# A change to a kernel

A Trainium2 kernel in raw Bass. Each change is traced through the code before it is run; then its result is given, and at the end why.

## The inputs

From the reference program:

~~~python
kernel_name = 'mk_gnn_preln_d1_gnn_r8_1a0c58'
_drawn_inputs = setup_inputs
def setup_inputs(seed: int=0):
    np.random.seed(seed)
    _w = jnp.asarray
    def _rec_inputs():
        import jax
        import jax.numpy as jnp
        _gk = jax.random.key(seed)
        x = -0.0003713 + 1 * jax.random.normal(jax.random.fold_in(_gk, 1), (12500, 128), jnp.float32)
        _s = jax.random.randint(jax.random.fold_in(_gk, 2), (100000,), 0, 12500, jnp.int32)
        _d = jax.random.randint(jax.random.fold_in(_gk, 3), (100000,), 0, 12500, jnp.int32)
        _loop = jnp.arange(12500, dtype=jnp.int32)
        src = jnp.concatenate([_s, _d, _loop])
        dst = jnp.concatenate([_d, _s, _loop])
        _o = jnp.argsort(dst, stable=True)
        src = src[_o]
        dst = dst[_o]
        return (x, src, dst)
    x, src, dst = _rec_inputs()
    def _L0_gnn_setup():
        import jax, jax.numpy as jnp
        import numpy as np
        N_NODES = 12500
        N_EDGES = 75000
        H = 128
        NUM_STEPS = 5
        key = jax.random.key(seed)
        ks = jax.random.split(key, 8)
        s = 0.05
        return {'x': jax.random.normal(ks[0], (N_NODES, H), dtype=jnp.float32), 'edge_index': jax.random.randint(ks[1], (2, N_EDGES), 0, N_NODES, dtype=jnp.int64), 'W_msg': jax.random.normal(ks[2], (H, H), dtype=jnp.float32) * s, 'b_msg': jax.random.normal(ks[3], (H,), dtype=jnp.float32) * s, 'W_ih': jax.random.normal(ks[4], (3 * H, H), dtype=jnp.float32) * s, 'W_hh': jax.random.normal(ks[5], (3 * H, H), dtype=jnp.float32) * s, 'b_ih': jax.random.normal(ks[6], (3 * H,), dtype=jnp.float32) * s, 'b_hh': jax.random.normal(ks[7], (3 * H,), dtype=jnp.float32) * s}
    _L0_gnn_all = _L0_gnn_setup()
    _L0_gnn_in = {k: v for k, v in _L0_gnn_all.items() if k in ('W_msg', 'b_msg', 'W_ih', 'W_hh', 'b_ih', 'b_hh')}
    del _L0_gnn_all
    return {'x': x, 'src': src, 'dst': dst, 'L0_gnn_W_msg': _L0_gnn_in['W_msg'], 'L0_gnn_b_msg': _L0_gnn_in['b_msg'], 'L0_gnn_W_ih': _L0_gnn_in['W_ih'], 'L0_gnn_W_hh': _L0_gnn_in['W_hh'], 'L0_gnn_b_ih': _L0_gnn_in['b_ih'], 'L0_gnn_b_hh': _L0_gnn_in['b_hh']}
def setup_inputs(seed=0):
    import zlib
    import numpy as np
    out = dict(_drawn_inputs(seed))
    spreads = {}
    factors = {}
    for name, (base, spread) in spreads.items():
        noise = np.random.default_rng([zlib.crc32(name.encode()), seed]).standard_normal(out[name].shape)
        drawn = base * np.exp(spread * noise) if base else spread * noise
        out[name] = jnp.asarray(drawn.astype(out[name].dtype))
    for name, factor in factors.items():
        out[name] = (out[name] * factor).astype(out[name].dtype)
    return out
~~~

## The kernel

This version passes the check below. Parts that the changes do not touch are left out, as marked.

~~~python
from contextlib import ExitStack
import concourse.bass as bass
from concourse import mybir
ALU = mybir.AluOpType
ACT = mybir.ActivationFunctionType
AX_X = mybir.AxisListType.X
F32 = mybir.dt.float32
F16 = mybir.dt.float16
BF16 = mybir.dt.bfloat16
F8 = mybir.dt.float8e4
F8W = mybir.dt.float8e5
I32 = mybir.dt.int32
U16 = mybir.dt.uint16
U8 = mybir.dt.uint8
P = 128
STEPS = 5
CHUNK = 512
GROUP = 4
# ... lines 19 to 21 left out
SCALE = 2048.0
HOT = 16.0
ONE8 = 56
EPS = 1e-5
SC_HALF = 8
# ... lines 27 to 30 left out
def build_fast(nc, ctx, flag_out, x, src, dst, W_msg, b_msg, W_ih, W_hh, b_ih, b_hh, out):
    N, H = x.shape
    E = src.shape[0]
    assert H == P
    NCH = -(-N // CHUNK)
    NPAD = NCH * CHUNK
    WIN = P
    HALF = CHUNK // 2
    NKEY = -(-N // HALF)
    NWIN = 4 * NCH
    assert WIN < N - (NCH - 1) * CHUNK < HALF and NKEY == 2 * NCH - 1
    K = E // (P - 3)
# ... lines 43 to 45 left out
    N1 = T1 * P
    C1 = N1 // CHUNK
    assert C1 * CHUNK == N1 and N1 < N
    GJ = 5
    GK = T1 // GJ
# ... lines 51 to 53 left out
    WLEN = 1216
# ... lines 55 to 58 left out
    K2 = 656
# ... lines 60 to 74 left out
    NT = -(-N // P)
# ... lines 76 to 88 left out
    def sem(name):
        return ctx.enter_context(nc.semaphore("fast_" + name))
# ... lines 91 to 94 left out
    with ExitStack() as mem:
        def sb(name, shape, dt):
            return mem.enter_context(nc.sbuf_tensor("f_" + name, shape, dt))
# ... lines 98 to 102 left out
        ps_deg = psum("ps_deg", [P, CHUNK], F32)
        ps_m = psum("ps_m", [P, CHUNK], F32)
# ... lines 105 to 112 left out
        hT = sb("hT", [P, NPAD], F32)
# ... lines 114 to 119 left out
        OH = ring[:, AW + RING * SET * P:AW + 2 * RING * SET * P].bitcast(F16)
        xbuf = ring[:, 0:NT * P].bitcast(F32).rearrange("p (t k) -> p t k", k=P)
# ... lines 122 to 134 left out
        dfull = work[:, 0:K + 2]
        blk = work[:, K + 2:2 * K + 2]
        dwin = work[:, 2 * K + 2:2 * K + 2 + WLEN]
        at = 2 * K + 2 + WLEN
        junk = work[:, at:at + K // 2].bitcast(BF16)
# ... lines 140 to 189 left out
        late = sb("late", [P, GK * P + GK * P // 2], I32)
        locT = late[:, 0:GK * P].bitcast(F32)
        codeT = late[:, GK * P:GK * P + GK * P // 2].bitcast(F16)
# ... lines 193 to 197 left out
        fill = late[:, GK * P:GK * P + T2C]
        slots = sb("slots", [P, 2 * K2], I32)
        pos_i = slots[:, 0:K2]
        rec = slots[:, K2:2 * K2]
        iota_h = sb("iota_h", [P, CHUNK], F16)
        iota_f = sb("iota_f", [P, P], F32)
        part_i = sb("part_i", [P, 1], I32)
        part_f = sb("part_f", [P, 1], F32)
        ident = sb("ident", [P, P], F32)
# ... lines 207 to 213 stand in the diff
        even_h = sb("even_h", [P, P], F16)
        upto_h = sb("upto_h", [P, P], F16)
        rows_h = sb("rows_h", [P, NKEY - 1 + P], F16)
# ... lines 217 to 225 left out
        nodeq = sb("nodeq", [P, GK + 1], F32)
        gs = sb("gs", [P, GK + 1], F32)
        gc = sb("gc", [P, GK + 1], F32)
        gidx = sb("gidx", [P, GK], I32)
        small = sb("small", [P, 16], F32)
        smalli = sb("smalli", [P, 4], I32)
# ... lines 232 to 237 stand in the diff
        bias_c = sb("bias_c", [P, 3], F32)
        deg = sb("deg", [P, CHUNK], F32)
        zeros_h = deg[:, 0:CHUNK // 2].bitcast(F16)
# ... lines 241 to 246 left out
        x_loaded = [sem("x_loaded_0"), sem("x_loaded_1")]
# ... lines 248 to 252 left out
        firsts_ready = sem("firsts_ready")
        pe_search = sem("pe_search")
        dve_search = sem("dve_search")
        blk_loaded = sem("blk_loaded")
        dwin_loaded = sem("dwin_loaded")
# ... lines 258 to 262 left out
        hots_ready = sem("hots_ready")
        columns_counted = sem("columns_counted")
        columns_ready = sem("columns_ready")
# ... lines 266 to 275 stand in the diff
        lnT_ready = sem("lnT_ready")
        lnT_copied = sem("lnT_copied")
        ln_stored = sem("ln_stored")
# ... lines 279 to 312 left out
        deg2_done = step_sem("deg2_done", "var_ready")
        deg_summed_up = step_sem("deg_summed_up", "std_ready")
# ... lines 315 to 343 left out
        X_PIECES = [[dense_piece(x, 0, T1)], other_pieces(x)]
# ... lines 345 to 348 left out
        LN_HALF = [(0, T1), (T1, NT)]
# ... lines 350 to 400 left out
        def _(sp):
            sp.wait_ge(pads_ready, 3)
            sp.dma_start(dfull[0:ROWS, 0:K], dst.rearrange("(p k) -> p k", k=K)).then_inc(dst_loaded, 16)
            sp.dma_start(dfull[0:ROWS - 1, K:K + 2], dst.rearrange("(p k) -> p k", k=K)[1:ROWS, 0:2]).then_inc(dst_loaded, 16)
# ... lines 405 to 411 left out
            for half in range(2):
                for rows, tile in X_PIECES[half]:
                    sp.dma_start(tile, rows).then_inc(x_loaded[half], 16)
            sp.dma_start(rec_dram.rearrange("(p t) o -> p (t o)", p=P)[:, 0:T2C], fill).then_inc(rec_filled, 16)
            sp.wait_ge(consts_ready, 1)
            for first, last in ((0, N1), (NT * P, 2 * NPAD)):
                rows = (last - first) // P
                sp.dma_start(hrows[first:last, :].rearrange("(p r) k -> p r k", p=P),
                             zeros_h[:, 0:2 * H].unsqueeze(1).to_broadcast([P, rows, 2 * H])).then_inc(zeros_stored, 16)
            sp.wait_ge(hi_ready, 2)
            sp.wait_ge(lo_ready, 2)
            sp.dma_start(hrows[N1:NT * P, :].rearrange("(t p) k -> p t k", p=P), lnrow).then_inc(ln_stored, 16)
# ... lines 424 to 432 left out
            for a in range(4):
                sp.wait_ge(scattered[a], 16 * 8 * ((K2 // 8 - a + 3) // 4))
# ... lines 435 to 442 left out
            with sp.If(fast > 0):
# ... lines 444 to 447 left out
                def load_deg(c):
                    sp.dma_start(deg[:], deg_dram[bass.ds(c, 1), :].to_broadcast([P, CHUNK])).then_inc(deg_loaded, 16)
                def reload_rows(s, u):
# ... lines 451 to 453 left out
                    sp.sem_inc(sp_turns, 1)
# ... lines 455 to 457 left out
                def body(cls, s, k, r):
                    q = number(cls, s, k)
                    end = cls == "C" and isinstance(k, int)
                    for u in range(UNITS):
                        sp.wait_ge(dense_done, q * UNITS + u + 1)
                        sp.sem_inc(sp_turns, 1)
                        if not (end and s is STEPS - 1):
                            load_a(u, chunk_of(cls, k) + 1 if cls == "A" else 0 if cls == "B" else k + 1)
                        if u == 4:
# ... lines 467 to 469 left out
                            sp.sem_inc(sp_turns, 1)
# ... lines 471 to 492 left out
        def _(pool):
            nc.gpsimd.iota(iota_i, pattern=[[1, CHUNK]], base=0, channel_multiplier=0).then_inc(iota_done, 1)
            nc.gpsimd.iota(part_i[:], pattern=[[0, 1]], base=0, channel_multiplier=1).then_inc(iota_done, 1)
            nc.gpsimd.iota(pos_i, pattern=[[P, K2]], base=T2C * P, channel_multiplier=1).then_inc(iota_done, 1)
            nc.gpsimd.iota(jj, pattern=[[1, K2]], base=0, channel_multiplier=0).then_inc(iota_done, 1)
            dst1 = dst.rearrange("(e o) -> e o", o=1)
            src1 = src.rearrange("(e o) -> e o", o=1)
            pool.wait_ge(dve_search, 1)
# ... lines 501 to 510 stand in the diff
                nc.gpsimd.indirect_dma_start(sg[:, k * P:(k + 1) * P], None, src1,
                                             bass.IndirectOffsetOnAxis(ap=gidx[:, k:k + 1], axis=0)).then_inc(groups_loaded, 16)
            pool.wait_ge(rec_filled, 16)
            pool.wait_ge(slots_ready, 1)
            for j in range(K2):
                lane = scattered[j // 8 % 4]
                if j == K2 // 2:
# ... lines 518 to 520 left out
                nc.gpsimd.indirect_dma_start(rec_dram, bass.IndirectOffsetOnAxis(ap=pos_i[:, j:j + 1], axis=0),
# ... lines 522 to 527 left out
            with pool.If(fast > 0):
                for s in range(STEPS):
                    if s > 0:
                        pool.wait_ge(rows_stored, s * 16 * NCH + 16 * (NA + 2) - 16 * NCH)
                    for cls, chunks in (("A", NA), ("B", NB), ("C", NC)):
                        for k in range(chunks):
                            col = (s % 2) * T2C + {"A": k * TA, "B": COL_B, "C": COL_C + k * TC}[cls]
                            for g in range(TILES[cls]):
# ... lines 536 to 538 left out
                                nc.gpsimd.indirect_dma_start(
                                    G[:, g * 2 * H:(g + 1) * 2 * H], None, hrows,
                                    bass.IndirectOffsetOnAxis(ap=idx_tab[:, col + g:col + g + 1], axis=0)).then_inc(gathered[i], 16)
        @block.scalar
        def _(act):
            act.wait_ge(weights_loaded, 16 * 10)
            act.wait_ge(w_turned, 1)
            nc.scalar.copy(wihT[:], ps_a[:, 0:3 * P])
            nc.scalar.copy(whhT[:], ps_b[:, 0:3 * P]).then_inc(w_copied, 1)
            act.wait_ge(w_turned, 2)
# ... lines 549 to 565 stand in the diff
                    act.wait_ge(lnT_ready, n + 1)
                    w = len(QUADS[n]) * P
                    nc.scalar.copy(hT[:, 4 * n * P:4 * n * P + w], six[n % 6][:, 0:w]).then_inc(lnT_copied, 1)
            for part in range(2):
                for b in range(GK // 4):
                    act.wait_ge(codes_turned, part * (GK // 4) + b + 1)
# ... lines 572 to 574 left out
            act.sem_inc(pair_taken, 3)
            for a in range(3):
                act.sem_inc(adj_stored[a], 16)
            for b in range(NBATCH):
                act.wait_ge(adj_stored[b % 3], 16 + 16 * (b // 3))
                for j in range(PAIRS):
                    n = b * PAIRS + j
                    act.wait_ge(pair_built, n + 10)
                    nc.scalar.activation(stage[b % 3][:, 2 * j * CHUNK:(2 * j + 2) * CHUNK], pairs[n % 3][:], ACT.Copy,
                                         scale=HOT, saturate=True).then_inc(pair_taken, 1)
# ... lines 585 to 587 left out
            with act.If(fast > 0):
                act.sem_inc(rows_copied, 1)
                act.sem_inc(rows_stored, 16)
                def gates(n):
                    act.wait_ge(pre_ready, n * 2 + 1)
                    nc.scalar.activation(r_sb, r_sb, ACT.Sigmoid, bias=bsum[:, 0:1]).then_inc(rz_ready, 1)
# ... lines 594 to 596 left out
                    nc.scalar.activation(n_sb, t_sb, ACT.Tanh, bias=bih_sb[:, 2:3]).then_inc(n_ready, 1)
                def rows(n, c):
# ... lines 599 to 605 left out
                    act.dma_start(hrows[bass.ds(at, CHUNK), :].rearrange("(b p) k -> p b k", p=P),
                                  rowbuf.rearrange("p (b k) -> p b k", k=2 * H)).then_inc(rows_stored, 16)
                def close(q, c, s, buf):
                    act.wait_ge(dense_done, q * UNITS + UNITS)
                    nc.scalar.copy(S_hi.rearrange("p (b k) -> p b k", k=P),
                                   sums[buf][:].rearrange("p (b k) -> p b k", k=2 * H)[:, :, 0:H]).then_inc(s_hi, 1)
                    act.wait_ge(s_turned, q + 1)
                    nc.scalar.mul(S_sb, ps_hn, 1.0 / (SCALE * HOT)).then_inc(s_ready, 1)
                    if s is 0:
                        act.wait_ge(deg_summed_up, q + 1)
                        act.sem_inc(act_turns, 1)
# ... lines 617 to 626 left out
                act.sem_inc(deg2_stored, 16)
# ... lines 628 to 632 left out
        def _(pe):
# ... lines 634 to 642 left out
            for g in range(3):
                mm = pe.matmul(ps_b[:, g:g + 1], lhsT=wihT[:, g * P:(g + 1) * P], rhs=bmsg_sb[:, 0:1], start=True, stop=True)
            mm.then_inc(w_turned, 1)
# ... lines 646 to 652 stand in the diff
                    if n >= 6:
                        pe.wait_ge(lnT_copied, n - 5)
                    for j, t in enumerate(QUADS[n]):
                        mm = pe.transpose(six[n % 6][:, j * P:(j + 1) * P], xbuf[:, t, :], ident[:])
                    mm.then_inc(lnT_ready, 1)
            pe.wait_ge(w_copied, 2)
            for w in range(NKEY):
                pe.wait_ge(hots_ready, w + 1)
                for b in range(2):
                    mm = pe.matmul(two_banks(ps_a)[:, b, :], lhsT=rows_h[:, NKEY - 1 - w:NKEY - 1 - w + P], rhs=two(hot_of(w))[:, b, :],
                                   start=(w == 0), stop=(w == NKEY - 1), skip_group_check=True)
            mm.then_inc(columns_counted, 1)
            pe.wait_ge(counts_ready, 1)
            pe.matmul(ps_m[:, 0:NWIN], lhsT=ones_f[:], rhs=picked[:], start=True, stop=True).then_inc(prefix_ready, 1)
            pe.wait_ge(columns_ready, 1)
            pe.sem_inc(rank_taken, 3)
            for w in range(NKEY):
                pe.wait_ge(rank_taken, w + 1)
                for b in range(2):
                    pe.matmul(two_banks(pairs[w % 3])[:, b, :], lhsT=upto_h[:], rhs=two(hot_of(w))[:, b, :], start=True, stop=False)
# ... lines 673 to 678 stand in the diff
            for part, tile in enumerate((loc_f, code_f)):
                pe.wait_ge(codes_ready, part + 1)
                for b in range(GK // 4):
# ... lines 682 to 685 left out
            pe.wait_ge(codes_copied, 2 * (GK // 4))
            pe.sem_inc(pair_built, 9)
            pe.matmul(ps_deg[:], lhsT=sel[:], rhs=zeros_h, start=True, stop=False)
            def add_degrees(n):
                at = (n // PAIRS) % 3
                j = n % PAIRS
                for a in range(2):
                    mm = pe.matmul(ps_deg[:], lhsT=sel[:], rhs=stage[at][:, (2 * j + a) * CHUNK:(2 * j + a + 1) * CHUNK],
                                   start=False, stop=False)
                return mm
            def build(i):
                for n in range(BODY * PAIRS):
# ... lines 698 to 700 left out
                    pe.sem_inc(build_turns, 1)
# ... lines 702 to 714 left out
            pe.matmul(ps_deg[:], lhsT=sel[:], rhs=zeros_h, start=False, stop=True).then_inc(deg_summed, 1)
            pe.wait_ge(bad_ready, 1)
            pe.matmul(ps_m[:, 0:1], lhsT=ones_f[:], rhs=bad[:, 7:8], start=True, stop=True).then_inc(bad_summed, 1)
            pe.wait_ge(bad_ready, 2)
            pe.matmul(ps_m[:, 0:8], lhsT=ones_f[:], rhs=bad[:], start=True, stop=True).then_inc(bad_summed, 1)
# ... lines 720 to 722 left out
            with pe.If(fast > 0):
                pe.sem_inc(pre_ready, 2)
                pe.sem_inc(t2_ready, 1)
                pe.sem_inc(gates_done, 1)
                pe.sem_inc(rows_turned, 1)
                for i in range(RING):
                    pe.sem_inc(set_done[i], 1)
# ... lines 730 to 777 left out
                def body(cls, s, k, buf):
# ... lines 779 to 781 left out
                    for t in range(T1):
# ... lines 783 to 793 left out
                        if t % UT == 0:
# ... lines 795 to 797 left out
                            pe.sem_inc(pe_turns, 1)
# ... lines 799 to 809 left out
                for quad in FIN_ORDER:
# ... lines 811 to 814 left out
                    for j, t in enumerate(QUADS[quad]):
                        mm = pe.transpose(fin[n % 2][:, j * P:(j + 1) * P], hT[:, t * P:(t + 1) * P], ident[:])
# ... lines 817 to 819 left out
        def _(dve):
            done = [0]
            def link(ins):
                done[0] += 1
                ins.then_inc(dve_step, 1)
                dve.wait_ge(dve_step, done[0])
            nc.vector.memset(dfull[96:P, :], PAST).then_inc(pads_ready, 1)
            nc.vector.memset(fill, NO_NODE).then_inc(pads_ready, 1)
            nc.vector.memset(xbuf[64:P, NT - 1, :], 0.0).then_inc(pads_ready, 1)
            nc.vector.memset(ones_f[:], 1.0)
# ... lines 830 to 835 stand in the diff
            link(nc.vector.tensor_copy(part_f[:], part_i[:]))
            link(nc.vector.tensor_copy(iota_f[:], iota_i[:, 0:P]))
# ... lines 838 to 847 stand in the diff
            nc.vector.tensor_tensor(sel[:], sel_f, firsts[:], ALU.mult)
            nc.vector.tensor_scalar(upto_h[:], iota_f[:], part_f[:, 0:1], None, ALU.is_ge)
            nc.vector.scalar_tensor_tensor(out=pick_h[:], in0=ident[:, P // 2:P], scalar=float(FIELD), in1=ident[:, 0:P // 2],
                                           op0=ALU.mult, op1=ALU.add)
            link(nc.vector.memset(rows_h[:], 0.0))
            nc.vector.memset(rows_h[:, NKEY - 1:NKEY - 1 + P // 2 + 1:P // 2], 1.0)
            link(nc.vector.memset(least[:], -1.0))
            link(nc.vector.memset(most[:], float(E)))
# ... lines 856 to 861 left out
                        nc.vector.memset(least[:, at], float(RANGES[cls][j + 1][0] * P))
            dve.drain().then_inc(consts_ready, 1)
# ... lines 864 to 869 stand in the diff
            link(nc.vector.tensor_scalar(junk[:, 0:P], ps_m[:, 0:P], nodeq[:, 0:1], 0.0, ALU.is_lt, ALU.add, accum_out=small[:, 3:4]))
# ... lines 871 to 894 stand in the diff
                dve.wait_ge(hi_ready, half + 1)
                nc.vector.scalar_tensor_tensor(out=to[:, :, H:2 * H], in0=xbuf[:, first:last, :], scalar=SCALE, in1=to[:, :, 0:H],
                                               op0=ALU.mult, op1=ALU.subtract).then_inc(lo_ready, 1)
            dve.wait_ge(blk_loaded, 16)
            link(nc.vector.tensor_scalar(junk, blk, nodeq[:, 0:1], 0.0, ALU.is_lt, ALU.add, accum_out=small[:, 4:5]))
            link(nc.vector.scalar_tensor_tensor(out=gs[:, 0:1], in0=small[:, 3:4], scalar=float(K), in1=small[:, 4:5], op0=ALU.mult, op1=ALU.add))
# ... lines 901 to 927 stand in the diff
                link(nc.vector.tensor_copy(q, i))
                link(nc.vector.scalar_tensor_tensor(out=a, in0=q, scalar=-float(T1), in1=f, op0=ALU.mult, op1=ALU.add))
# ... lines 930 to 935 left out
                link(nc.vector.tensor_scalar(beyond, f, float(N1), None, ALU.is_ge))
# ... lines 937 to 939 left out
            b_f, b_q, b_a = (work[:, v * K2:(v + 1) * K2].bitcast(F32) for v in range(3))
            link(nc.vector.tensor_copy(jf, jj))
            link(nc.vector.tensor_scalar(jf, jf, small[:, 9:10], 99.0, ALU.is_lt, ALU.mult))
# ... lines 943 to 950 left out
            link(nc.vector.tensor_copy(upper, tmp_i))
            link(nc.vector.tensor_scalar(val_b, tmp_i, float(HOT_UP - HOT_LOW), float(HOT_LOW), ALU.mult, ALU.add))
# ... lines 953 to 962 stand in the diff
            link(nc.vector.tensor_scalar(b_f, tmp_i, float(TA * P), -float(NC * TA * P + 1), ALU.mult, ALU.add))
            link(nc.vector.copy_predicated(chunk_at, mask, b_f))
# ... lines 965 to 971 left out
            dve.drain()
            link(nc.vector.tensor_tensor_scan(col_cum, col_cnt, col_cnt, 0.0, ALU.add, ALU.max))
            link(nc.vector.tensor_scalar(picked[:].rearrange("p (w u) -> p w u", u=2), by_window, col_cum[:, K2 - 1:K2], None, ALU.mult))
            dve.sem_inc(counts_ready, 1)
            link(nc.vector.tensor_tensor(col_cum, col_cum, col_cnt, ALU.subtract))
# ... lines 977 to 979 left out
            link(nc.vector.tensor_copy(total[:], ps_m[:, 0:NWIN]))
            link(nc.vector.tensor_tensor_scan(cum[:], total[:], total[:], 0.0, ALU.add, ALU.max))
            link(nc.vector.tensor_tensor(begin[:], cum[:], total[:], ALU.subtract))
            first_of = by_chunk(begin[:])[:, :, 0:1].to_broadcast([P, NCH, 4])
# ... lines 984 to 996 left out
            for w in range(NKEY):
                dve.wait_ge(ranked, w + 1)
                nc.vector.copy_predicated(two(pos), two(hot_of(w).bitcast(U8)), two_banks(pairs[w % 3])).then_inc(rank_taken, 1)
                dve.wait_ge(rank_taken, w + 4)
            for part in (slice(0, K2 // 2), slice(K2 // 2, K2)):
# ... lines 1002 to 1014 left out
                link(nc.vector.tensor_scalar(pos_i[:, part], pos_i[:, part], P - 1, None, ALU.bitwise_and))
                link(nc.vector.scalar_tensor_tensor(out=pos[:, part], in0=pos_i[:, part], scalar=float(T2P), in1=tmp_i[:, part],
# ... lines 1017 to 1024 stand in the diff
            dve.wait_ge(groups_loaded, 16 * 2 * GK)
            positions(sg, g_f, g_q, g_a, sg)
            link(nc.vector.tensor_scalar(g_q.bitcast(I32), sg, CHUNK - 1, None, ALU.bitwise_and))
            link(nc.vector.tensor_copy(g_a, g_q.bitcast(I32)))
            dve.drain().then_inc(codes_ready, 1)
            link(nc.vector.tensor_scalar(sg, sg, CHUNK.bit_length() - 1, None, ALU.logical_shift_right))
            link(nc.vector.tensor_tensor(g_f.rearrange("p (k e) -> p k e", e=P), dg.rearrange("p (k e) -> p k e", e=P),
                                         nodeq[:, 0:GK].unsqueeze(2).to_broadcast([P, GK, P]), ALU.subtract))
# ... lines 1033 to 1035 left out
            link(nc.vector.tensor_scalar(g_t, g_f, 0.0, NO_CODE, ALU.is_lt, ALU.mult))
# ... lines 1037 to 1039 left out
            dve.drain().then_inc(codes_ready, 1)
            dve.wait_ge(w_copied, 2)
            nc.vector.tensor_tensor(bsum[:], bih_sb[:], bhh_sb[:], ALU.add)
            dve.wait_ge(codes_copied, 2 * (GK // 4))
# ... lines 1044 to 1050 left out
            with dve.Fori(0, NBATCH // BODY) as i:
                for b in range(BODY):
# ... lines 1053 to 1059 left out
                    for v in range(BATCH):
                        m = slot * BATCH + v
                        ins = nc.vector.tensor_scalar(hot_rw[:, m * HALF:(m + 1) * HALF], iota_p[:, 0:HALF], pairT[:, bass.ds(col + v, 1)],
                                                      byteT[:, bass.ds(col + v, 1)], ALU.is_equal, ALU.mult)
                        if v % 2 == 1:
                            ins.then_inc(hot_ready, 1)
# ... lines 1066 to 1070 left out
            dve.drain().then_inc(deg1_ready, 1)
            dve.sem_inc(bad_ready, 1)
# ... lines 1073 to 1077 left out
            dve.drain().then_inc(bad_ready, 1)
            dve.wait_ge(bad_summed, 2)
            link(nc.vector.tensor_reduce(small[:, 11:12], ps_m[:, 0:8], AX_X, ALU.add))
            nc.vector.tensor_scalar(flag_sb[0:1, :], small[0:1, 11:12], 0.0, None, ALU.is_le).then_inc(flag_ready, 1)
# ... lines 1082 to 1093 left out
            dve.drain().then_inc(tables_ready, 1)
            fast = dve.value_load(flag_sb[0:1, 0:1], min_val=0, max_val=1)
            with dve.If(fast > 0):
                dve.sem_inc(h_ready, 1)
                def update(n, c):
# ... lines 1099 to 1101 left out
                    dve.sem_inc(dve_turns, 1)
# ... lines 1103 to 1115 left out
                    nc.vector.tensor_tensor(t_sb, h_c, n_sb, ALU.subtract).then_inc(upd_step, 1)
# ... lines 1117 to 1124 left out
                    nc.vector.scalar_tensor_tensor(out=lo, in0=h_c, scalar=SCALE, in1=hi,
                                                   op0=ALU.mult, op1=ALU.subtract).then_inc(h_ready, 1)
                def add_parts(q, s, buf):
                    dve.wait_ge(s_hi, q + 1)
                    dve.wait_ge(s_turned, q)
                    dve.sem_inc(dve_turns, 1)
# ... lines 1131 to 1133 left out
                    if s is 0:
                        dve.wait_ge(deg2_done, q + 1)
                        dve.wait_ge(deg_loaded, q * 16 + 16)
                        dve.sem_inc(dve_turns, 1)
                        nc.vector.tensor_tensor(deg[:], ps_in, deg[:], ALU.add).then_inc(deg_summed_up, 1)
                def body(cls, s, k, buf):
                    n = number(cls, s, k)
                    col = {"A": k * TA, "B": COL_B, "C": k * TC + COL_C}[cls]
                    for g in range(TILES[cls]):
# ... lines 1143 to 1146 left out
                        ins = nc.vector.tensor_scalar(OH[:, g * HALF:g * HALF + w], iota_h[:, 0:w], loc[:, bass.ds(col + g, 1)],
                                                      HOT, ALU.is_equal, ALU.mult)
                        if g % SET == size(cls, i) - 1:
                            ins.then_inc(oh_ready[i], 1)
# ... lines 1151 to 1154 left out
                    if s is 0:
# ... lines 1156 to 1159 left out
                        dve.sem_inc(dve_turns, 1)
                        hot = OH.rearrange("p (g w) -> p g w", w=HALF)
                        first = 0
                        for j, (a, b) in enumerate(RANGES[cls]):
                            ins = nc.vector.tensor_reduce(hot_a[:, j * WIN:(j + 1) * WIN],
                                                          hot[:, first:b + 1, 0:WIN].rearrange("p g w -> p w g"), AX_X, ALU.add)
                            if j > 0:
                                ins = nc.vector.tensor_reduce(hot_b[:, j * WIN:(j + 1) * WIN],
                                                              hot[:, a:first, WIN:HALF].rearrange("p g w -> p w g"), AX_X, ALU.add)
                            first = b + 1
                        ins.then_inc(parts_step, 1)
# ... lines 1171 to 1181 left out
                for part in range(4):
                    dve.wait_ge(fin_loaded[part], 16 * len(X_FINAL[part]))
                    for _ in range(FIN_QUADS[part]):
                        tiles = QUADS[FIN_ORDER[n]]
                        dve.wait_ge(fin_turned, n + 1)
                        xs = xbuf[:, tiles[0]:tiles[-1] + 1, :]
# ... lines 1188 to 1191 left out
def build_general(nc, ctx, steps_only, verdict, x, src, dst, W_msg, b_msg, W_ih, W_hh, b_ih, b_hh, out):
    N, H = x.shape
    E = src.shape[0]
    assert H == P
    NCH = -(-N // CHUNK)
    NPAD = NCH * CHUNK
    NT = -(-N // P)
    K = -(-E // (P * 2 * SC_HALF)) * 2 * SC_HALF
# ... lines 1200 to 1212 left out
    with ExitStack() as mem:
        def sb(name, shape, dt):
            return mem.enter_context(nc.sbuf_tensor(name, shape, dt))
        def psum(name, shape, dt):
            return mem.enter_context(nc.psum_tensor(name, shape, dt))
        def sem(name):
            return steps_only[name] if name in steps_only else ctx.enter_context(nc.semaphore(name))
# ... lines 1220 to 1225 left out
        ps_deg = psum("ps_deg", [P, CHUNK], F32)
# ... lines 1227 to 1248 left out
        part_f = sb("part_f", [P, 1], F32)
        ident = sb("ident", [P, P], F32)
        ident_h = sb("ident_h", [P, P], F16)
        before = sb("before", [P, P], F32)
        ones_f = sb("ones_f", [P, P], F32)
# ... lines 1254 to 1273 left out
        hT = sb("hT", [P, NPAD], F32)
# ... lines 1275 to 1283 left out
        OH = mid[:, 0:OHR * CHUNK // 2].bitcast(F16)
        srz = lnrow[:].rearrange("p t a k -> p (t a k)").bitcast(F32)
        S = srz[:, 0:CHUNK]
# ... lines 1287 to 1316 left out
        x_loaded = [sem("x_loaded_0"), sem("x_loaded_1")]
        var_ready = sem("var_ready")
        std_ready = sem("std_ready")
# ... lines 1320 to 1369 left out
        def _(sp):
# ... lines 1371 to 1373 left out
            with sp.If(fast < 1):
                sp.wait_ge(edges_padded, 2)
                for flat, tile in ((src, src_sb), (dst, dst_sb)):
                    sp.dma_start(tile[0:FULL, :], flat[0:FULL * K].rearrange("(p k) -> p k", k=K)).then_inc(edges_loaded, 16)
                    sp.dma_start(tile[FULL:P, 0:REM], flat[FULL * K:E].rearrange("(a k) -> a k", a=1)).then_inc(edges_loaded, 16)
# ... lines 1379 to 1383 left out
                sp.dma_start(hrows[NT * P:NPAD, :].rearrange("(p r) k -> p (r k)", p=P),
                             zeros[:, 0:(NPAD - NT * P) // P * 2 * H]).then_inc(zeros_stored, 16)
# ... lines 1386 to 1392 left out
                for g in range(NLN):
# ... lines 1394 to 1396 left out
                    for rows, tile in x_tiles(x, g, xg[:, g % 2]):
                        sp.dma_start(tile, rows).then_inc(x_loaded[g % 2], 16)
# ... lines 1399 to 1401 left out
                for h in range(2):
                    sp.wait_ge(scattered[h], 16 * SC_HALF * (K // (2 * SC_HALF)))
# ... lines 1404 to 1430 left out
        def _(pool):
            pool.wait_ge(verdict_loaded, 16)
            fast = pool.value_load(verdict_sb[0:1, 0:1], min_val=0, max_val=1)
            with pool.If(fast < 1):
# ... lines 1435 to 1445 left out
                with pool.Fori(1, K // (2 * SC_HALF) + 1) as i:
                    for h in range(2):
                        pool.wait_ge(slots_filled[h], i)
                        pool.sem_inc(pool_turns, 1)
# ... lines 1450 to 1457 left out
                with pool.Fori(0, STEPS) as s:
                    pool.wait_ge(rows_stored, s * (16 * NCH) + 16 * NLN)
                    first = pool.snap(s * total * 8)
                    with pool.Fori(first + 8 * ISETS, first + total * 8 + 8 * ISETS, 8 * ISETS) as v:
                        for i in range(ISETS):
                            pool.wait_ge(sets_done, (v // 8) + i)
                            pool.wait_ge(idx_loaded[i], v // 2)
                            pool.sem_inc(pool_turns, 1)
                            for j in range(GROUP):
                                k, m = (i % 2) * GROUP + j, i * GROUP + j
                                nc.gpsimd.indirect_dma_start(
                                    G[:, k * 2 * H:(k + 1) * 2 * H], None, hrows,
                                    bass.IndirectOffsetOnAxis(ap=idx_slot[:, m:m + 1], axis=0)).then_inc(gathered[i % 2][j], 16)
        @block.scalar
        def _(act):
            act.wait_ge(verdict_loaded, 16)
            fast = act.value_load(verdict_sb[0:1, 0:1], min_val=0, max_val=1)
            with act.If(fast < 1):
# ... lines 1476 to 1487 left out
                for n in range(NLN + 1):
# ... lines 1489 to 1491 left out
                    if n < NLN:
                        act.wait_ge(var_ready, n + 1)
                        nc.scalar.activation(std[:], mv[:, :, 1], ACT.Sqrt).then_inc(std_ready, 1)
                def scale_sum(q, first):
# ... lines 1496 to 1498 left out
                    nc.scalar.mul(S, ps_agg[:, bass.ds((q % 2) * CHUNK, CHUNK)], 1.0 / SCALE).then_inc(s_ready, 1)
                def gates(q):
# ... lines 1501 to 1503 left out
                    nc.scalar.activation(z_sb, ps_z[:], ACT.Sigmoid, bias=bsum[:, 1:2]).then_inc(rz_ready, 1)
# ... lines 1505 to 1624 left out
        def _(dve):
            dve.wait_ge(verdict_loaded, 16)
            fast = dve.value_load(verdict_sb[0:1, 0:1], min_val=0, max_val=1)
            with dve.If(fast < 1):
                done = [0]
                def link(ins):
                    done[0] += 1
                    ins.then_inc(dve_step, 1)
                    dve.wait_ge(dve_step, done[0])
# ... lines 1634 to 1700 left out
                for g in range(NLN):
# ... lines 1702 to 1711 left out
                    for t in range(LNT):
                        last = nc.vector.tensor_scalar(xt[:, t, :], xt[:, t, :], mv[:, t, 0:1], rstd[:, t:t + 1], ALU.subtract, ALU.mult)
# ... lines 1714 to 1733 left out
                def hots(n0, c):
                    start = dve.value_load(chunk_end[0:1, bass.ds(c, 1)], min_val=0, max_val=GMAX)
                    end = dve.value_load(chunk_end[0:1, bass.ds(c + 1, 1)], min_val=1, max_val=GMAX)
                    with dve.Fori(start, end) as g:
                        n = dve.snap(g + n0)
                        dve.wait_ge(sets_done, n + 1)
                        for j in range(GROUP):
                            hot = OH[:, bass.ds(((n % (OHR // GROUP)) * GROUP + j) * CHUNK, CHUNK)]
                            ins = nc.vector.tensor_scalar(hot, iota_h[:], loc_tab[:, bass.ds(g * GROUP + j, 1)], None, ALU.is_equal)
# ... lines 1743 to 1770 left out
                for g in range(NLN):
# ... lines 1772 to 1774 left out
                    for part in range(2):
                        ins = nc.vector.scalar_tensor_tensor(out=xt, in0=rows[:, :, part * H:(part + 1) * H], scalar=1.0 / SCALE,
# ... lines 1777 to 1802 left out
~~~

## The check

Each version is built for the chip and then run in the instruction-level simulator with its race detector on. The run must end, and the outputs must be finite and agree with the reference within bounds. A version can fail by a data race, a semaphore race, a deadlock, NaN or inf, wrong values, a read of memory that it has not written, or a refusal by the build. The simulator fills memory that was never written with NaN and refuses most reads of bytes that still belong to an earlier tile.

## Change 1, to the kernel above

~~~diff
--- before.py
+++ after.py
@@ -207,7 +207,6 @@
         ident_h = sb("ident_h", [P, P], F16)
         before = sb("before", [P, P], F32)
         ones_f = sb("ones_f", [P, P], F32)
-        last_f = sb("last_f", [P, P], F32)
         firsts = sb("firsts", [P, P], F32)
         sel_f = work[:, K + 2:K + 2 + P].bitcast(F32)
         sel = sb("sel", [P, P], F16)
@@ -232,6 +231,7 @@
         bad = sb("bad", [P, 8], F32)
         flag_sb = sb("flag_sb", [1, 1], I32)
         lnm = sb("lnm", [P, 3, NT], F32)
+        eps_col = sb("eps_col", [P, 1], F32)
         wihT = sb("wihT", [P, 3 * P], F32)
         whhT = sb("whhT", [P, 3 * P], F32)
         wfT = sb("wfT", [P, 3 * P], F32)
@@ -266,10 +266,10 @@
         ranked = sem("ranked")
         rank_taken = sem("rank_taken")
         scattered = [sem(f"scattered_{a}") for a in range(4)]
-        centred = sem("centred")
+        rows_summed = sem("rows_summed")
         squared = sem("squared")
-        var_ready = sem("var_ready")
         std_ready = sem("std_ready")
+        ln_scaled = sem("ln_scaled")
         ln_ready = sem("ln_ready")
         hi_ready = sem("hi_ready")
         lo_ready = sem("lo_ready")
@@ -501,10 +501,11 @@
             nc.gpsimd.indirect_dma_start(blk, None, dst.rearrange("(p k) -> p k", k=K),
                                          bass.IndirectOffsetOnAxis(ap=smalli[:, 0:1], axis=0)).then_inc(blk_loaded, 16)
             pool.wait_ge(dve_search, 2)
-            nc.gpsimd.indirect_dma_start(dwin, None, dst1, bass.IndirectOffsetOnAxis(ap=smalli[:, 1:2], axis=0)).then_inc(dwin_loaded, 16)
-            pool.wait_ge(dve_search, 3)
             nc.gpsimd.indirect_dma_start(d2d, None, dst1, bass.IndirectOffsetOnAxis(ap=smalli[:, 2:3], axis=0)).then_inc(list_loaded, 16)
             nc.gpsimd.indirect_dma_start(d2s, None, src1, bass.IndirectOffsetOnAxis(ap=smalli[:, 2:3], axis=0)).then_inc(list_loaded, 16)
+            pool.wait_ge(dve_search, 3)
+            nc.gpsimd.indirect_dma_start(dwin, None, dst1, bass.IndirectOffsetOnAxis(ap=smalli[:, 1:2], axis=0)).then_inc(dwin_loaded, 16)
+            pool.wait_ge(dve_search, 4)
             for k in range(GK):
                 nc.gpsimd.indirect_dma_start(dg[:, k * P:(k + 1) * P], None, dst1,
                                              bass.IndirectOffsetOnAxis(ap=gidx[:, k:k + 1], axis=0)).then_inc(groups_loaded, 16)
@@ -549,17 +550,32 @@
             nc.scalar.copy(wfT[:], ps_a[:, 0:3 * P])
             nc.scalar.copy(bias_c[:], ps_b[:, 0:3]).then_inc(w_copied, 1)
             for half, (first, last) in enumerate(LN_HALF):
-                xs = xbuf[:, first:last, :]
-                act.wait_ge(centred, half + 1)
-                nc.scalar.activation(hT[:, first * P:last * P].rearrange("p (t k) -> p t k", k=P), xs, ACT.Square).then_inc(squared, 1)
-                act.wait_ge(var_ready, half + 1)
-                nc.scalar.activation(lnm[:, 2, first:last], lnm[:, 1, first:last], ACT.Sqrt).then_inc(std_ready, 1)
+                act.wait_ge(x_loaded[half], 16 * len(X_PIECES[half]))
+                for t in range(first, last):
+                    ins = nc.scalar.activation(hT[:, t * P:(t + 1) * P], xbuf[:, t, :], ACT.Copy, accum_out=lnm[:, 0, t:t + 1])
+                ins.then_inc(rows_summed, 1)
+                act.wait_ge(rows_summed, 2 * half + 1)
+                nc.scalar.mul(lnm[:, 0, first:last], lnm[:, 0, first:last], -1.0 / H).then_inc(rows_summed, 1)
+                act.wait_ge(rows_summed, 2 * half + 2)
+                for t in range(first, last):
+                    ins = nc.scalar.activation(hT[:, t * P:(t + 1) * P], xbuf[:, t, :], ACT.Square, bias=lnm[:, 0, t:t + 1],
+                                               accum_out=lnm[:, 1, t:t + 1])
+                ins.then_inc(squared, 1)
+            act.wait_ge(squared, 2)
+            nc.scalar.activation(lnm[:, 2, :], lnm[:, 1, :], ACT.Sqrt, bias=eps_col[:, 0:1], scale=1.0 / H).then_inc(std_ready, 1)
+            act.wait_ge(ln_scaled, 1)
+            for first, last in LN_HALF:
+                for t in range(first, last):
+                    ins = nc.scalar.activation(xbuf[:, t, :], xbuf[:, t, :], ACT.Relu, bias=lnm[:, 1, t:t + 1], scale=lnm[:, 2, t:t + 1])
+                ins.then_inc(ln_ready, 1)
             for half, (first, last) in enumerate(LN_HALF):
                 xs = xbuf[:, first:last, :]
                 act.wait_ge(ln_ready, half + 1)
                 if half == 1:
                     act.wait_ge(lnT_ready, T1 // 4)
                     act.wait_ge(lo_ready, 1)
+                if half == 0:
+                    act.wait_ge(rank_taken, 3 + NKEY)
                 to = hr[:, :, 0:H] if half == 0 else lnrow[:, :, 0:H]
                 nc.scalar.mul(to, xs, SCALE).then_inc(hi_ready, 1)
                 for n in range(first // 4, -(-last // 4)):
@@ -646,7 +662,7 @@
             pe.wait_ge(firsts_ready, 1)
             pe.matmul(ps_m[:, 0:P], lhsT=ones_f[:], rhs=firsts[:], start=True, stop=True).then_inc(pe_search, 1)
             pe.wait_ge(firsts_ready, 2)
-            pe.matmul(ps_m[:, 0:1], lhsT=last_f[:], rhs=gs[:, GK:GK + 1], start=True, stop=True).then_inc(pe_search, 1)
+            pe.matmul(ps_deg[:, 0:1], lhsT=ones_f[:], rhs=small[:, 12:13], start=True, stop=True).then_inc(pe_search, 1)
             def turn_x(half):
                 pe.wait_ge(ln_ready, half + 1)
                 for n in range(LN_HALF[half][0] // 4, -(-LN_HALF[half][1] // 4)):
@@ -673,6 +689,7 @@
                     mm = pe.matmul(two_banks(pairs[w % 3])[:, b, :], lhsT=pick_h[:, w:w + 1].to_broadcast([P, P]), rhs=two(col_pre)[:, b, :],
                                    start=False, stop=True)
                 mm.then_inc(ranked, 1)
+            pe.wait_ge(rank_taken, 3 + NKEY)
             turn_x(0)
             turn_x(1)
             pe.wait_ge(lnT_copied, len(QUADS))
@@ -830,6 +847,7 @@
             nc.vector.memset(even_h[:], 1.0 / HOT)
             nc.vector.memset(deg[:], 0.0)
             nc.vector.memset(bad[:], 0.0)
+            nc.vector.memset(eps_col[:], EPS)
             nc.vector.memset(hT[:, NT * P:NPAD], 0.0)
             dve.wait_ge(iota_done, 4)
             nc.vector.tensor_copy(iota_h[:], iota_i)
@@ -838,10 +856,8 @@
             nc.vector.tensor_scalar(ident[:], iota_f[:], part_f[:, 0:1], None, ALU.is_equal)
             nc.vector.tensor_scalar(ident_h[:], iota_f[:], part_f[:, 0:1], None, ALU.is_equal)
             nc.vector.tensor_scalar(before[:], iota_f[:], part_f[:, 0:1], None, ALU.is_gt)
-            nc.vector.tensor_scalar(small[:, 0:1], part_f[:], float(P - 1), None, ALU.is_equal)
             nc.vector.tensor_scalar(small[:, 1:2], part_f[:], float(T1), None, ALU.mult)
             link(nc.vector.tensor_scalar(sel_f, iota_f[:], -float(GJ), part_f[:, 0:1], ALU.mult, ALU.add))
-            nc.vector.tensor_scalar(last_f[:], ones_f[:], small[:, 0:1], None, ALU.mult)
             nc.vector.tensor_scalar(nodeq[:], iota_f[:, 0:GK + 1], float(GJ), small[:, 1:2], ALU.mult, ALU.add)
             nc.vector.tensor_scalar(firsts[:], sel_f, 0.0, None, ALU.is_ge)
             link(nc.vector.tensor_scalar(sel_f, sel_f, float(GJ), 1.0 / HOT, ALU.is_lt, ALU.mult))
@@ -864,6 +880,8 @@
             dve.wait_ge(dst_loaded, 32)
             link(nc.vector.tensor_copy(small[:, 2:3], dfull[:, 0:1]))
             nc.vector.tensor_scalar(firsts[:], ident[:], small[:, 2:3], None, ALU.mult).then_inc(firsts_ready, 1)
+            nc.vector.tensor_scalar(junk, dfull[:, 0:K], float(N1), 0.0, ALU.is_lt, ALU.add, accum_out=small[:, 12:13]
+                                    ).then_inc(firsts_ready, 1)
             link(nc.vector.tensor_tensor(blk_f, dfull[:, 0:K], dfull[:, 1:K + 1], ALU.subtract))
             link(nc.vector.tensor_reduce(bad[:, 0:1], blk_f, AX_X, ALU.max))
             dve.wait_ge(pe_search, 1)
@@ -871,24 +889,14 @@
             link(nc.vector.tensor_scalar(small[:, 3:4], small[:, 3:4], -1.0, 0.0, ALU.add, ALU.max))
             link(nc.vector.tensor_copy(smalli[:, 0:1], small[:, 3:4]))
             dve.sem_inc(dve_search, 1)
-            def centre(half):
-                first, last = LN_HALF[half]
-                xs = xbuf[:, first:last, :]
-                dve.wait_ge(x_loaded[half], 16 * len(X_PIECES[half]))
-                link(nc.vector.tensor_reduce(lnm[:, 0, first:last], xs, AX_X, ALU.add))
-                link(nc.vector.tensor_scalar(lnm[:, 0, first:last], lnm[:, 0, first:last], 1.0 / H, None, ALU.mult))
-                nc.vector.tensor_tensor(xs, xs, lnm[:, 0, first:last].unsqueeze(2).to_broadcast([P, last - first, H]), ALU.subtract
-                                        ).then_inc(centred, 1)
-            def normalise(half):
-                first, last = LN_HALF[half]
-                xs = xbuf[:, first:last, :]
-                dve.wait_ge(squared, half + 1)
-                link(nc.vector.tensor_reduce(lnm[:, 1, first:last], hT[:, first * P:last * P].rearrange("p (t k) -> p t k", k=P), AX_X, ALU.add))
-                nc.vector.tensor_scalar(lnm[:, 1, first:last], lnm[:, 1, first:last], 1.0 / H, EPS, ALU.mult, ALU.add).then_inc(var_ready, 1)
-                dve.wait_ge(std_ready, half + 1)
-                link(nc.vector.reciprocal(lnm[:, 2, first:last], lnm[:, 2, first:last]))
-                nc.vector.scalar_tensor_tensor(out=xs, in0=xs, scalar=0.0, in1=lnm[:, 2, first:last].unsqueeze(2).to_broadcast([P, last - first, H]),
-                                               op0=ALU.max, op1=ALU.mult).then_inc(ln_ready, 1)
+            dve.wait_ge(pe_search, 2)
+            link(nc.vector.tensor_copy(small[:, 6:7], ps_deg[:, 0:1]))
+            nc.vector.tensor_scalar(bad[:, 3:4], small[:, 6:7], -1.0, float(E - P * K2), ALU.mult, ALU.add)
+            link(nc.vector.scalar_tensor_tensor(out=small[:, 7:8], in0=part_f[:], scalar=float(K2), in1=small[:, 6:7], op0=ALU.mult, op1=ALU.add))
+            link(nc.vector.tensor_scalar(small[:, 8:9], small[:, 7:8], float(E - K2), None, ALU.min))
+            link(nc.vector.tensor_tensor(small[:, 9:10], small[:, 7:8], small[:, 8:9], ALU.subtract))
+            link(nc.vector.tensor_copy(smalli[:, 2:3], small[:, 8:9]))
+            dve.sem_inc(dve_search, 1)
             def low(half):
                 first, last = LN_HALF[half]
                 to = hr if half == 0 else lnrow
@@ -901,27 +909,6 @@
             link(nc.vector.tensor_scalar(small[:, 5:6], gs[:, 0:1], float(E - WLEN), None, ALU.min))
             link(nc.vector.tensor_copy(smalli[:, 1:2], small[:, 5:6]))
             dve.sem_inc(dve_search, 1)
-            centre(0)
-            dve.wait_ge(dwin_loaded, 16)
-            for k in range(1, GK + 1):
-                link(nc.vector.tensor_scalar(junk[:, 0:WLEN], dwin, nodeq[:, k:k + 1], 0.0, ALU.is_lt, ALU.add, accum_out=gc[:, k:k + 1]))
-            link(nc.vector.tensor_scalar(gs[:, 1:GK + 1], gc[:, 1:GK + 1], small[:, 5:6], None, ALU.add))
-            dve.drain().then_inc(firsts_ready, 1)
-            nc.vector.tensor_scalar(bad[:, 2:3], gc[:, GK:GK + 1], -(WLEN - 0.5), None, ALU.add)
-            link(nc.vector.tensor_tensor(gc[:, 0:GK], gs[:, 1:GK + 1], gs[:, 0:GK], ALU.subtract))
-            link(nc.vector.tensor_reduce(bad[:, 1:2], gc[:, 0:GK], AX_X, ALU.max))
-            link(nc.vector.tensor_scalar(bad[:, 1:2], bad[:, 1:2], -float(P), None, ALU.add))
-            link(nc.vector.tensor_scalar(gc[:, 0:GK], gs[:, 0:GK], float(E - P), None, ALU.min))
-            link(nc.vector.tensor_copy(gidx[:], gc[:, 0:GK]))
-            dve.wait_ge(pe_search, 2)
-            link(nc.vector.tensor_copy(small[:, 6:7], ps_m[:, 0:1]))
-            nc.vector.tensor_scalar(bad[:, 3:4], small[:, 6:7], -1.0, float(E - P * K2), ALU.mult, ALU.add)
-            link(nc.vector.scalar_tensor_tensor(out=small[:, 7:8], in0=part_f[:], scalar=float(K2), in1=small[:, 6:7], op0=ALU.mult, op1=ALU.add))
-            link(nc.vector.tensor_scalar(small[:, 8:9], small[:, 7:8], float(E - K2), None, ALU.min))
-            link(nc.vector.tensor_tensor(small[:, 9:10], small[:, 7:8], small[:, 8:9], ALU.subtract))
-            link(nc.vector.tensor_copy(smalli[:, 2:3], small[:, 8:9]))
-            dve.sem_inc(dve_search, 1)
-            centre(1)
             def positions(node, f, q, a, i):
                 link(nc.vector.tensor_copy(f, node))
                 link(nc.vector.tensor_scalar(i, f, 1.0 / T1, 0.5 / T1 - 0.5, ALU.mult, ALU.add))
@@ -953,10 +940,25 @@
             link(nc.vector.tensor_scalar(tmp_i, d2s, CHUNK - 1, None, ALU.bitwise_and))
             link(nc.vector.tensor_scalar(d2d, d2d, -float(N1), None, ALU.add))
             link(nc.vector.scalar_tensor_tensor(out=rec, in0=d2d, scalar=10, in1=tmp_i, op0=ALU.logical_shift_left, op1=ALU.bitwise_or))
+            dve.wait_ge(dwin_loaded, 16)
+            for k in range(1, GK + 1):
+                link(nc.vector.tensor_scalar(junk[:, 0:WLEN], dwin, nodeq[:, k:k + 1], 0.0, ALU.is_lt, ALU.add, accum_out=gc[:, k:k + 1]))
+            link(nc.vector.tensor_scalar(gs[:, 1:GK + 1], gc[:, 1:GK + 1], small[:, 5:6], None, ALU.add))
+            dve.drain()
+            nc.vector.tensor_scalar(bad[:, 2:3], gc[:, GK:GK + 1], -(WLEN - 0.5), None, ALU.add)
+            link(nc.vector.tensor_tensor(gc[:, 0:GK], gs[:, 1:GK + 1], gs[:, 0:GK], ALU.subtract))
+            link(nc.vector.tensor_reduce(bad[:, 1:2], gc[:, 0:GK], AX_X, ALU.max))
+            link(nc.vector.tensor_scalar(bad[:, 1:2], bad[:, 1:2], -float(P), None, ALU.add))
+            link(nc.vector.tensor_scalar(gc[:, 0:GK], gs[:, 0:GK], float(E - P), None, ALU.min))
+            link(nc.vector.tensor_copy(gidx[:], gc[:, 0:GK]))
+            dve.sem_inc(dve_search, 1)
             dve.drain()
             for w in range(NKEY):
                 nc.vector.scalar_tensor_tensor(out=hot_of(w).bitcast(U8), in0=key_b, scalar=float(w), in1=val_b, op0=ALU.is_equal, op1=ALU.mult
                                                ).then_inc(hots_ready, 1)
+            dve.wait_ge(std_ready, 1)
+            link(nc.vector.reciprocal(lnm[:, 2, :], lnm[:, 2, :]))
+            nc.vector.tensor_tensor(lnm[:, 1, :], lnm[:, 0, :], lnm[:, 2, :], ALU.mult).then_inc(ln_scaled, 1)
             link(nc.vector.tensor_scalar(tmp_i, d2s, CHUNK.bit_length() - 1, None, ALU.logical_shift_right))
             link(nc.vector.tensor_scalar(mask, tmp_i, float(NC), None, ALU.is_ge))
             link(nc.vector.tensor_scalar(chunk_at, tmp_i, float(TC * P), float(COL_C * P - 1), ALU.mult, ALU.add))
@@ -1017,8 +1019,6 @@
                                                     op0=ALU.mult, op1=ALU.add))
                 link(nc.vector.tensor_copy(pos_i[:, part], pos[:, part]))
                 dve.sem_inc(slots_ready, 1)
-            normalise(0)
-            normalise(1)
             low(0)
             low(1)
             g_f, g_q, g_a = (work[:, v * GK * P:(v + 1) * GK * P].bitcast(F32) for v in range(3))
~~~

### Trace

1. Hunks in order.
   - SBUF: `last_f` (512 B) is removed and `eps_col` [P,1] added. Semaphores: `centred` and `var_ready` go, `rows_summed` and `ln_scaled` come.
   - Pool: the `d2d`/`d2s` loads move before `dwin`; waits on `dve_search` become 2, 3, 4.
   - ACT: computes row sums, squares, one Sqrt and the Relu. It touches `hT`, `xbuf` and `lnm`, and gains a wait on `rank_taken`.
   - PE: the second search matmul goes to `ps_deg[:, 0:1]` from `small[:, 12:13]`; a `rank_taken` wait precedes `turn_x(0)`.
   - DVE: `eps_col` memset; `last_f` work removed; a count of `dst < N1`; `centre` and `normalise` removed; the list start moves earlier; the `dwin` search moves after `rec`; reciprocal and `ln_scaled` follow the hots.

2. Does the new count equal the old one? E = 100000+100000+12500 = 212500, K = 212500//125 = 1700. The old matmul picked `gs[:, GK]` at partition 127, the number of edges with dst below 5·GK + 127·T1 = T1 + 127·T1 = N1. The new op counts `dfull[:, 0:K] < N1` per partition; rows 125..127 hold PAST and should add nothing. `ones_f` sums 128 partitions to the same number. Each count is at most 1700 and the total at most 212500, exact in fp32. `junk` is K//2 = 850 words, or 1700 bf16, so the output fits. Equal.

3. `firsts_ready` goes to 1 on the `firsts` op and to 2 on the counting op, both DVE, a strict FIFO queue. PE wait 1 needs only the first. Could PE's second matmul collide with DVE's read of `ps_m[:, 0:P]`, now that no drain stands between? The output is `ps_deg`, a separate full-bank [P,512] F32 tensor, so the banks differ. DVE reads it after `pe_search` 2. The next printed write of `ps_deg` is the `zeros_h` matmul, behind `codes_copied`, which follows far later DVE work. No collision.

4. `dve_search` values. 1: `smalli[:, 0:1]` linked, then `blk`. 2: `smalli[:, 2:3]` linked, then the lists. 3: after `blk_loaded`, `smalli[:, 1:2]`, then `dwin`. 4: after `gidx`, then the GK group loads. Pool waits match in order, and each index is written and linked before its increment. DVE waits `blk_loaded`, then `dwin_loaded`, each issued under an earlier increment. No cycle.

5. Can the moved `dwin` search destroy list work? `dwin` is work[3402:4618]; `junk[:, 0:WLEN]` covers 608 words from 4618. `b_f, b_q, b_a` are work[0:1968], overlapping only `dfull` and the first 266 words of `blk`, both consumed before `positions` in DVE order. `rec` is in `slots`. The places of `d2d`, `d2s`, `key_b`, `val_b`, `tmp_i` are in left-out lines, so overlap with work[3402:5468] cannot be settled. No printed line shows one.

6. ACT statistics, half 0. `x_loaded[0]` is waited at 16·len. Copy for t = 0..T1-1 writes `hT` and `lnm[:, 0, t]`; the last raises `rows_summed` to 1. ACT waits 1, multiplies by -1/H, raises to 2, waits 2. Square with that bias then writes `hT` and the sum of squares. Half 1 gives 3 and 4, waited as 2·1+1 and 2·1+2. The Trainium skill's Vector engine page warns that a ScalarE accumulator result used as the next operand is stale without a semaphore; here both hand-overs have one, and ACT is strict FIFO, so the last tile's increment covers the earlier tiles. `squared` reaches 2 before Sqrt.

7. Formula: sqrt(sumsq/H + eps), reciprocal r, then `lnm[:, 1]` = (-mean)·r. Relu(x·r - mean·r) equals max(x-mean,0)·r since r > 0. Zero-filled pad rows give r = 1/sqrt(1e-5), result 0, finite. Per-partition bias and scale pointers are legal on ScalarE.

8. Who writes `eps_col` before Sqrt? The DVE memset stands before the drain that raises `consts_ready`. ACT's path there passes `w_turned` 2, for weight turning by PE; `ident` is written before the same drain. PE's own wait is left out, but transposes need `ident`, and the existing ordering for it carries `eps_col` too. The pad memset of `xbuf[64:P, NT-1]` reaches ACT through `pads_ready` 3, SP and `x_loaded`.

9. `lnm` on DVE: `std_ready` 1 follows the one Sqrt over all tiles, so overwriting `lnm[:, 1]` is after Sqrt's read. `link` completes the reciprocal before the product; `ln_scaled` then frees ACT's Relu. DVE reaches that wait after issuing all hots; ACT needs only loads and weight turning before Sqrt. No circular wait.

10. Early `hT` writes: does something else occupy it? In the old order the squares in `hT` stayed live from before the hots until `normalise`, after slot ranking, so no list or rank buffer shared those bytes then. Only the early search phase is newly exposed; its printed buffers `dfull`, `blk`, `dwin`, `junk` are in `work`. The location of `blk_f` is left out.

11. The removed `normalise` also delayed `ln_ready` until ranking ended. What does that lost order expose? PE `turn_x(0)` writes `six`, possibly the banks of `pairs`. The new PE wait on `rank_taken` 3+NKEY closes it: PE adds 3 and DVE adds one per `copy_predicated`, 49 in all, so 52 means every read is complete. ACT has the same wait before writing `hr`. Half 1 still waits `lo_ready` 1, raised after slot computation, so `lnrow` is no earlier relative to DVE's slots. Only `hr` now may be written during the slot-part loop; whether a buffer of that loop lies in `hr` is left out.

12. End of the chain: ACT hi half 0 raises `hi_ready` 1; DVE `low(0)` raises `lo_ready` 1; ACT half 1 proceeds once `lnT_ready` is T1//4, which its own copies let PE reach. PE needs `lnT_copied` n-5 for n ≥ 6, fed by ACT's loop. DVE reads `xbuf` only after `hi_ready`, behind `ln_ready`. It drains without a cycle.

13. Weighing. Values, semaphore counts and PSUM use hold in the printed lines. The riskiest new access is PE and ACT starting the normalised half 0 (`six`, `hr`) while ranking might still run; `wait_ge(rank_taken, 3 + NKEY)` on both engines closes it for the ranking itself. What remains is aliasing in left-out lines, chiefly `hr` and the moved lists. A pass is forecast; a data race would be the likeliest failure.

Verdict before the run: it passes the check (chance of passing: 71 in 100).

### Result

The version passed the check.

## Why change 1 passed

A near version failed with a data race:

~~~text
PsumBankConflict: PSUM bank conflict (core 0): DVE READ(f_ps_m) and the earlier PE WRITE(f_ps_m) both use PSUM bank 7, partitions 0-31, and nothing orders them: the earlier instruction is PE instruction #12 and engine DVE is only synchronized with PE instructions through #11.
Prior Instruction I-17240 :  PE Matmult wait:S[fast_firsts_ready]>=2 out=[dt.float32@f_ps_m_set+128:[[512, 128], [1, 1]]] in=[dt.float32@f_small_set+12:[[16, 128], [1, 1]], dt.float32@f_ones_f_set:[[128, 128], [1, 128]]] start_tensor_calc=True stop_tensor_calc=True tile_size=(128, 128) tile_position=(0, 0)  update:S[fast_pe_search]++1
[cut]
~~~

From that version to this one:

~~~diff
--- before.py
+++ after.py
@@ -663,5 +663,5 @@
             pe.matmul(ps_m[:, 0:P], lhsT=ones_f[:], rhs=firsts[:], start=True, stop=True).then_inc(pe_search, 1)
             pe.wait_ge(firsts_ready, 2)
-            pe.matmul(ps_m[:, P:P + 1], lhsT=ones_f[:], rhs=small[:, 12:13], start=True, stop=True).then_inc(pe_search, 1)
+            pe.matmul(ps_deg[:, 0:1], lhsT=ones_f[:], rhs=small[:, 12:13], start=True, stop=True).then_inc(pe_search, 1)
             def turn_x(half):
                 pe.wait_ge(ln_ready, half + 1)
@@ -690,4 +690,5 @@
                                    start=False, stop=True)
                 mm.then_inc(ranked, 1)
+            pe.wait_ge(rank_taken, 3 + NKEY)
             turn_x(0)
             turn_x(1)
@@ -890,5 +891,5 @@
             dve.sem_inc(dve_search, 1)
             dve.wait_ge(pe_search, 2)
-            link(nc.vector.tensor_copy(small[:, 6:7], ps_m[:, P:P + 1]))
+            link(nc.vector.tensor_copy(small[:, 6:7], ps_deg[:, 0:1]))
             nc.vector.tensor_scalar(bad[:, 3:4], small[:, 6:7], -1.0, float(E - P * K2), ALU.mult, ALU.add)
             link(nc.vector.scalar_tensor_tensor(out=small[:, 7:8], in0=part_f[:], scalar=float(K2), in1=small[:, 6:7], op0=ALU.mult, op1=ALU.add))
~~~

The second search matmul now has no DVE-side gate behind the first result's read. Before, `firsts_ready` reached 2 at a `dve.drain()` that stood, in DVE order, after the read of `ps_m[:, 0:P]`. Now the counting op into `small[:, 12:13]` raises it to 2 before `dve.wait_ge(pe_search, 1)`, so PE may write the second result while DVE still reads the first.

The near version wrote `ps_m[:, P:P + 1]`: other columns, same bank. Its message names that Matmult, waiting `fast_firsts_ready]>=2` with output at `f_ps_m_set+128`, against a DVE READ of `f_ps_m` in PSUM bank 7, partitions 0-31. DVE was synchronized only through PE #11, while the Matmult is #12. The DVE instruction is cut off; likely it is the `ps_m[:, 0:P]` count, which waits for `pe_search` 1 only, since the other read waits for 2.

`ps_deg[:, 0:1]` keeps this right: `ps_deg` is its own [P, CHUNK] F32 tensor, 2048 bytes per partition, one full bank. DVE reads it after `pe_search` 2, and the next printed PE write there is far behind.

The deciding rule, order by bank and quadrant rather than by address, comes from the message and from the Trainium skill's PSUM page. The chip was not run.

The trace in hindsight. The forecast was right. Step 3 decided it: it asked whether the second matmul could meet DVE's read of `ps_m[:, 0:P]` and closed it with the separate bank, which the near run bears out. Step 13 ranked the ranking waits as riskier; the run printed says nothing on those.

Step 11 is false in "Only `hr` now may be written during the slot-part loop". After `rank_taken` 52, `turn_x(0)` also writes `six` and ACT copies half 0 into `hT`, both possibly during that loop.

Step 10 holds for half 0 only. In the old ACT loop the Square of half 1 stood behind `act.wait_ge(var_ready, half + 1)` of half 0, which `normalise(0)` raised after the slot loop. So the half-1 columns of `hT` may newly be written during the list and hots phases too, not only in the early search phase.

The other numbers recount: K 1700, `dwin` 3402 to 4618, 608 words, 266 words, 49 keys. Steps 5, 8, 10 and 11 rested partly on left-out lines; the pass settles those aliasing and ordering doubts for the simulator only.

To carry over. When a semaphore increment moves ahead of an engine's PSUM read, check whether the matmul it releases writes the same bank and partitions as that read, even at other columns.
